# A change to a kernel

A Trainium2 kernel in raw Bass. Each change is traced through the code before it is run; then its result is given, and at the end why.

## The inputs

From the reference program:

~~~python
kernel_name = 'mk_adaln_attn_ffn_d1_seqx_r4_608ff7'
~~~

The reference program's inputs, by name, type and shape:

~~~text
x: float32 [64, 64, 512]
itok_B_0_7: int32 [64]
itok_B_0_6: int32 [64]
L0_cond_weights: float32 [8, 64, 64]
L0_attn_Wq: float32 [512, 2048]
L0_attn_Wk: float32 [512, 2048]
L0_attn_Wv: float32 [512, 2048]
L0_attn_Wb: float32 [512, 16]
L0_attn_bb: float32 [16]
L0_attn_Wg: float32 [512, 2048]
L0_attn_Wo: float32 [2048, 512]
L0_attn_qconv_w: float32 [2048, 4]
L0_attn_qconv_b: float32 [2048]
L0_attn_kconv_w: float32 [2048, 4]
L0_attn_kconv_b: float32 [2048]
L0_attn_qn_w: float32 [128]
L0_attn_qn_b: float32 [128]
L0_attn_kn_w: float32 [128]
L0_attn_kn_b: float32 [128]
L0_cond2_W: float32 [512, 512]
L0_cond2_A: float32 [8, 16, 512]
L0_cond2_Bm: float32 [8, 512, 16]
L0_cond2_scalings: float32 [8]
L0_ffn_weight: float32 [512, 512]
L0_ffn_bias: float32 [512]
~~~

## The kernel

This version passes the check below. Parts that the changes do not touch are left out, as marked.

~~~python
from contextlib import ExitStack
import concourse.bass as bass
from concourse import mybir
F32 = mybir.dt.float32
F32R = mybir.dt.float32r
BF16 = mybir.dt.bfloat16
I32 = mybir.dt.int32
ALU = mybir.AluOpType
ACT = mybir.ActivationFunctionType
AX = mybir.AxisListType
P = 128
LN_EPS = 1e-5
FFN_EPS = 1e-8
QB = 127.0
ROUND = 1.5 * 2.0**23
SLOT_TILES = {
    0: ([("z", 0, None, 0), ("o", -1, 2, 0)], [("o", -1, 2, 1), ("bt", 0, None, 0)]),
    1: ([("o", -1, 2, 2)], [("o", -1, 2, 3)]),
# ... lines 19 to 47 stand in the diff
    B, L, D = x.shape
    H = Wb.shape[1]
    DK = Wq.shape[1] // H
    KC = D // P
    TOK = B * L
    GROUP = 512
    GROUPS = TOK // GROUP
    HT = GROUP // P
    ROWS = GROUP // L
    SET = 4
    SETS = H // SET
    UNITS = GROUPS * H
    HALF = GROUP // 2
    HROWS = ROWS // 2
# ... lines 62 to 68 stand in the diff
    w_heads = {n: w.rearrange("(k p) (h c) -> h p k c", p=P, c=P) for n, w in (("q", Wq), ("k", Wk), ("g", Wg))}
    wv_parts = Wv.rearrange("(k p) (s c) -> s k p c", p=P, s=SETS)
    wo_rows = Wo.rearrange("(h p) d -> h p d", p=P)
    keep_rows = nc.dram_tensor("keep_rows", [H, TOK], F32).ap()
    parts = {n: nc.dram_tensor(f"parts_{n}", [H, P, 2, 512], F32).ap() for n in "qkgvo"}
    parts_w2 = nc.dram_tensor("parts_w2", [KC, P, 2, 512], F32).ap()
    gamma_row = nc.dram_tensor("gamma_row", [D], F32).ap()
    with ExitStack() as ctx:
        def sb(name, shape, dt=F32):
# ... lines 78 to 83 left out
        w_big = {n: sb(f"w{n}", [P, 2, KC, D], F32R) for n in "ov"}
# ... lines 85 to 87 left out
        acc = sb("acc", [P, 2, HT, D])
# ... lines 89 to 91 left out
        c_ = {n: sb(f"c_{n}", [P, C_RING, GROUP]) for n in "qk"}
        sq = {n: sb(f"sq_{n}", [P, 2, GROUP]) for n in "qk"}
        rstd = sb("rstd", [P, GROUP])
        r_parts = sb("r_parts", [P, GROUP], F32R)
        keep = sb("keep", [P, 2, HALF])
        decay = sb("decay", [P, HALF])
# ... lines 98 to 107 stand in the diff
        xam_hi, xam_lo = sb("xam_hi", [P, HALF], F32R), sb("xam_lo", [P, HALF], F32R)
        x2_hi, x2_lo = sb("x2_hi", [P, KC, HALF], F32R), sb("x2_lo", [P, KC, HALF], F32R)
        wb = sb("wb", [P, 2 * KC * H + P - H], F32R)
        ident = sb("ident", [P, P])
        ident_bf = sb("ident_bf", [P, P], BF16)
# ... lines 113 to 116 left out
        conv = sb("conv", [P, 2, H, 5])
        ln = {"q": sb("ln_q", [P, 3]), "k": sb("ln_k", [P, 3])}
        bb_col = sb("bb_col", [H, 1])
        ad_scale = sb("ad_scale", [P, B])
# ... lines 121 to 126 left out
        st = sb("st", [P, 12, HT])
        pj_a, pj_b = bank("pj_a"), bank("pj_b")
        cen = {"q": bank("cen_q"), "k": bank("cen_k")}
        var = bank("var")
        m0 = bank("m0")
# ... lines 132 to 146 stand in the diff
            tap0_q tap0_k tap_q tap_k silu_q silu_k shi_q shi_k slo_q slo_k gated
            sq_q sq_k cc_q cc_k seed newton_a newton_b rr r_hi r_split n_q n_k aff_q aff_k
            scanned og_odd oghi oglo ht_hi beta_done keep_done x2_hi xam_mul xam_hi xam_lo ssq absmax small
            row_seed qa qb quant biased scaled""".split()
# ... lines 151 to 160 stand in the diff
            if 0 <= U - 3 < UNITS:
                ring_order.append(("pv", U - 3, 0))
        ring_no = {t: n for n, t in enumerate(ring_order)}
        def ring_bank(kind, n, t):
            return ring[ring_no[kind, n, t] % 2]
        def made(kind, n, t=0):
            no = ring_no[kind, n, t]
            return S[f"ring_mm{no % 2}"], no // 2 + 1
        def taken(kind, n, t=0):
            no = ring_no[kind, n, t]
            return S[f"ring_free{no % 2}"], no // 2 + 1
        def made_sem(kind, n, t=0):
            return made(kind, n, t)[0]
        def taken_sem(kind, n, t=0):
            return taken(kind, n, t)[0]
        def split_blocks(U):
            if U < 0:
                return [("q", 0), ("k", 0), ("g", 0)]
            own = [(n, U + 1) for n in "qkg"] if U + 1 < H else []
            return own[:1] + SPLIT_PARTS.get(U, []) + own[1:]
        split_order = [b for U in range(-1, H + 3) for b in split_blocks(U)]
        split_no = {b: n for n, b in enumerate(split_order)}
# ... lines 183 to 186 left out
        def block_both(name, n):
            if name in "qkg":
                return w_both[name][:].rearrange("p t k c -> p t (k c)").bitcast(F32)
            return w_big[name][:, :, n % 4, :].bitcast(F32)
        def block_src(name, n):
            if name in "qkg":
# ... lines 193 to 199 stand in the diff
        def rows8(ap):
            return ap.rearrange("p (b t) -> p b t", t=L)
        def even_odd(ap, b):
            return ap.rearrange("p (i b t) -> p b i t", b=2, t=L)[:, b]
        ctx.enter_context(nc.allow_non_contiguous_dma(reason="small columns, loaded once"))
        block = ctx.enter_context(nc.Block())
        @block.sync
        def _(sp):
            def save(name, n):
                sp.dma_start(parts[name][n], block_both(name, n)).then_inc(S[f"saved_{name}"], 16)
            def load_raw(block_):
                name, n = block_
# ... lines 212 to 221 stand in the diff
                if g:
                    sp.wait_ge(*made("cond", g - 1, HT - 1))
                for b in range(ROWS):
                    subj = sp.value_load(subj_row[0:1, bass.ds(g * ROWS + b, 1)], min_val=0, max_val=cond_w.shape[0] - 1)
                    at = L * (b % 2)
# ... lines 227 to 249 left out
            def load_o(s, part):
                if part == 0:
                    if s % SETS:
                        sp.wait_ge(*made("o", s - 1, HT - 1))
                    else:
# ... lines 255 to 260 stand in the diff
                    if g == 0:
# ... lines 262 to 311 stand in the diff
                if first or U < H + 3:
# ... lines 313 to 320 stand in the diff
                    load_head("q", U + 1)
                    load_head("k", U + 1)
                if 0 <= U - 1 < UNITS:
# ... lines 324 to 331 stand in the diff
                    sp.dma_start(bias_b, ffn_b.rearrange("(o d) -> o d", o=1).broadcast_to([P, D])).then_inc(S["rows_in"], 16)
                if h == 8 and 1 <= g < GROUPS:
                    for part in range(SET):
# ... lines 335 to 351 stand in the diff
            G = nc.gpsimd
            pool.memset(ident[:], 0.0).then_inc(S["setup_pool"], 1)
            pool.memset(cond_pair[:], 0.0).then_inc(S["setup_pool"], 1)
            pool.memset(wb[:].bitcast(F32), 0.0).then_inc(S["setup_pool"], 1)
# ... lines 356 to 373 left out
                G.tensor_tensor(lo, raw_slot(name, no), hi.bitcast(F32), ALU.subtract).then_inc(S["w_split"], 1)
# ... lines 375 to 388 left out
            def add_bias(g, t):
                if g == 0 and t == 0:
                    pool.wait_ge(S["rows_in"], 32)
                pool.wait_ge(*made("x2", g, t))
                a = acc[:, g % 2, t, :]
                G.tensor_tensor(a, a, bias_b, ALU.add).then_inc(S["biased"], 1)
            for b in split_blocks(-1):
                split_lo(b)
            for U in range(SLOTS):
# ... lines 398 to 408 left out
                for b in blocks:
                    if b[0] in "kg":
# ... lines 411 to 418 stand in the diff
            V = nc.vector
            count = [0]
            def step(ins):
                count[0] += 1
                ins.then_inc(S["setup_dve"], 1)
                dve.wait_ge(S["setup_dve"], count[0])
# ... lines 425 to 436 left out
            for j in range(4):
                step(V.tensor_scalar(pick[:, j, :], ones, signs[:, j, :], 0.0, ALU.mult, ALU.add))
            dve.wait_ge(S["wb_in"], 16)
# ... lines 440 to 485 stand in the diff
                                ring_bank("cond", g, t)[:].rearrange("p (k c) -> p k c", k=KC),
                                ht_hi[:, :, t * P:(t + 1) * P].bitcast(F32), ALU.subtract).then_inc(taken_sem("cond", g, t), 1)
            def keep_row(g):
# ... lines 489 to 496 stand in the diff
                dve.wait_ge(*made("bt", g))
                V.tensor_copy(beta_tok[:].rearrange("p i h -> p (i h)"), ring_bank("bt", g, 0)[:, 0:HT * H]
                              ).then_inc(taken_sem("bt", g), 1)
# ... lines 500 to 516 left out
                V.tensor_tensor(x2_lo[:, :, cols], ring_bank("x2", g, t)[:].rearrange("p (k c) -> p k c", k=KC),
                                x2_hi[:, :, cols].bitcast(F32), ALU.subtract).then_inc(taken_sem("x2", g, t), 1)
# ... lines 519 to 522 left out
                V.tensor_tensor(rows8(xam[:]), rows8(ring_bank("xa", g, i)[:, 0:HALF]), sc.broadcast_to([P, HROWS, L]),
                                ALU.mult).then_inc(taken_sem("xa", g, i), 1)
# ... lines 525 to 555 left out
            def quantize(g, t):
                no = HT * g + t + 1
                a = hb[:, t % 2, :]
                V.tensor_scalar(a, a, st[:, 7, t:t + 1], QB, ALU.mult, ALU.min).then_inc(S["qa"], 1)
                dve.wait_ge(S["qa"], no)
                V.tensor_scalar(a, a, -QB, ROUND, ALU.max, ALU.add).then_inc(S["qb"], 1)
# ... lines 562 to 569 stand in the diff
                dve.wait_ge(*made("f", g, t))
                if g == 0 and t == 0:
                    dve.wait_ge(S["rows_in"], 32)
# ... lines 573 to 576 left out
                a = acc[:, g % 2, t, :]
                V.tensor_tensor(a, a, bank_[:], ALU.add).then_inc(taken_sem("f", g, t), 1)
            def take(U, at):
# ... lines 580 to 585 stand in the diff
                        beta_columns(n)
                    elif kind == "v":
# ... lines 588 to 653 left out
            for U in range(SLOTS):
# ... lines 655 to 675 left out
                if 0 <= U - 3 < UNITS:
                    gate_out(U - 3)
# ... lines 678 to 686 stand in the diff
                act.wait_ge(S[f"raw_in{no % RAW_SLOTS}"], 16 * (no // RAW_SLOTS + 1))
                if name in "qkg":
                    if n:
                        act.wait_ge(S[f"proj_{name}"], n)
                        act.wait_ge(S[f"saved_{name}"], 16 * n)
                else:
                    if n >= SET:
                        act.wait_ge(*made(name, n // SET - 1, HT - 1))
                        act.wait_ge(S[f"saved_{name}"], 16 * (n // SET * SET))
                    elif name == "o":
                        act.wait_ge(S["w2_out"], 64)
                A.activation(block_tile(name, n)[0], raw_slot(name, no), ACT.Identity).then_inc(S["w_hi_done"], 1)
# ... lines 699 to 703 left out
            def beta_rows(g):
                act.wait_ge(*made("z", g))
# ... lines 706 to 713 stand in the diff
                if t > 1:
                    act.wait_ge(*made("h", g, t - 2))
                elif g:
                    act.wait_ge(*made("h", g - 1, t + 2))
# ... lines 718 to 720 left out
            def dense_out(g, t):
                bank_ = ring_bank("h", g, t)
                act.wait_ge(*made("h", g, t))
                if t > 1:
                    act.wait_ge(S["quant"], HT * g + t - 1)
# ... lines 726 to 734 stand in the diff
            def row_seed(g, p):
                pair = slice(2 * p, 2 * p + 2)
                act.wait_ge(S["small"], SMALL * (PAIRS * g + p) + 1)
                A.activation(st[:, 3, pair], st[:, 2, pair], ACT.Abs_reciprocal_sqrt).then_inc(S["row_seed"], 1)
            def turned(g, t):
# ... lines 740 to 753 stand in the diff
                        x2_high(n, t)
                    elif kind == "h":
# ... lines 756 to 789 left out
            def gate(u):
# ... lines 791 to 793 left out
                A.activation(gt[:, u % GT_RING, :], pj["g"][:], ACT.Silu).then_inc(S["gated"], 1)
            def gated_hi(u):
                act.wait_ge(*taken("pv", u))
                act.wait_ge(S["og_odd"], u + 1)
# ... lines 798 to 807 stand in the diff
                    squares("q", U - 1)
# ... lines 809 to 842 left out
        def _(pe):
            T = nc.tensor
            def three(psum, pairs, start=True, stop=True):
                last = None
                for n, (lh, ll, rh, rl) in enumerate(pairs):
                    for m, (a, b) in enumerate(((lh, rh), (lh, rl), (ll, rh))):
# ... lines 849 to 878 stand in the diff
                    pe.wait_ge(S[f"ring_free{no % 2}"], no // 2)
# ... lines 880 to 888 left out
            def make_z(g):
                pe.wait_ge(*taken("cond", g, HT - 1))
                free_bank("z", g)
                three(ring_bank("z", g, 0)[:], [(wb[:, 2 * H * k:2 * H * k + P], wb[:, 2 * H * k + H:2 * H * k + H + P],
                                                 ht_hi[:, k, :], ht_lo[:, k, :]) for k in range(KC)]
                      ).then_inc(made_sem("z", g), 1)
            def make_beta_columns(g):
# ... lines 896 to 902 stand in the diff
                if t == 0:
                    if s < SETS:
                        pe.wait_ge(S["w_split"], split_no["v", s * SET + 3] + 1)
# ... lines 906 to 923 left out
            def turn_x2(g, t):
                pe.wait_ge(*taken("o", SETS * g + SETS - 1, t))
                free_bank("x2", g, t)
                for k in range(KC):
                    mm = T.transpose(ring_bank("x2", g, t)[:, k * P:(k + 1) * P], acc[:, g % 2, t, k * P:(k + 1) * P], ident[:])
                mm.then_inc(made_sem("x2", g, t), 1)
            def adapter_down(g, i):
                pe.wait_ge(*taken("x2", g, 2 * i + 1))
                free_bank("xa", g, i)
# ... lines 933 to 944 stand in the diff
            def turn_xq(g, t):
                pe.wait_ge(S["quant"], HT * g + t + 1)
                free_bank("xqt", g, t)
                for k in range(KC):
                    mm = T.transpose(ring_bank("xqt", g, t)[:].bitcast(BF16)[:, k * P:(k + 1) * P],
                                     xq[:, t % 2, k * P:(k + 1) * P], ident_bf[:])
                mm.then_inc(made_sem("xqt", g, t), 1)
            def ffn(g, t):
                pe.wait_ge(*taken("xqt", g, t))
                free_bank("f", g, t)
                for k in range(KC):
# ... lines 956 to 965 stand in the diff
                        make_beta_columns(n)
                    elif kind == "v":
# ... lines 968 to 1035 left out
            def attend(u):
# ... lines 1037 to 1040 left out
                for b in range(ROWS):
                    at, cols = L * (b % 2), slice(b // 2 * L, (b // 2 + 1) * L)
                    mm = T.matmul((ring_bank("pv", u, 0), m0)[b % 2][:, cols], v[at:at + L, s % 2, b // 2, j * P:(j + 1) * P],
                                  decay[at:at + L, cols], start=True, stop=True)
# ... lines 1045 to 1050 stand in the diff
                    project("k", U)
                if U % 2 == 0 and 2 <= U <= UNITS:
# ... lines 1053 to 1090 left out
~~~

## The check

Each version is built for the chip and then run in the instruction-level simulator with its race detector on. The run must end, and the outputs must be finite and agree with the reference within bounds. A version can fail by a data race, a semaphore race, a deadlock, NaN or inf, wrong values, a read of memory that it has not written, or a refusal by the build. The simulator fills memory that was never written with NaN and refuses most reads of bytes that still belong to an earlier tile. The race detector takes semaphore waits and drains, with what follows from them, as order. Queue order serves between TensorE's matmuls and transposes, except in the row-tile case below; on another engine it does not order a compute instruction's write after an earlier compute instruction's read, whatever the distance. It also counts as data races, when nothing orders them, two engines on one PSUM bank and 32-partition quadrant, reads included; two matmuls from different row tiles of one tiling mode into one bank and quadrant; and two Pool instructions in which different Q7 cores both read or both write the same 16 partitions, the cores being counted from each operand's start partition. A wait on an engine's compute instruction covers its earlier compute instructions. Most reads of SBUF or PSUM bytes last written under another tensor's name are refused, padding included.

## Change 1, to the kernel above

~~~diff
--- before.py
+++ after.py
@@ -19,29 +19,52 @@
     2: ([("v", 0, 0, 0)], [("v", 0, 0, 1)]),
     3: ([("v", 0, 0, 2), ("v", 0, 0, 3)], [("o", -1, 3, 0)]),
     4: ([("o", -1, 3, 1)], [("o", -1, 3, 2), ("o", -1, 3, 3)]),
-    5: ([("x2", -1, None, 0), ("v", 0, 1, 0), ("x2", -1, None, 1)], [("xa", -1, None, 0), ("v", 0, 1, 1)]),
-    6: ([("h", -1, None, 0)], [("x2", -1, None, 2), ("h", -1, None, 1), ("x2", -1, None, 3)]),
-    7: ([("v", 0, 1, 2), ("small", -1, None, 0), ("xa", -1, None, 1)],
-        [("v", 0, 1, 3), ("quant", -1, None, 0), ("quant", -1, None, 1), ("h", -1, None, 2)]),
-    8: ([("xqt", -1, None, 0), ("xqt", -1, None, 1), ("h", -1, None, 3)],
-        [("f", -1, None, 0), ("f", -1, None, 1), ("small", -1, None, 1)]),
-    9: ([("o", 0, 0, 0), ("o", 0, 0, 1), ("quant", -1, None, 2), ("quant", -1, None, 3)],
-        [("xqt", -1, None, 2), ("o", 0, 0, 2), ("xqt", -1, None, 3), ("o", 0, 0, 3)]),
-    10: ([("f", -1, None, 2), ("v", 0, 2, 0)], [("f", -1, None, 3), ("v", 0, 2, 1)]),
-    11: ([("v", 0, 2, 2)], [("v", 0, 2, 3)]),
+    5: ([("v", 0, 1, 0), ("x2", -1, None, 0)], [("v", 0, 1, 1), ("x2", -1, None, 1)]),
+    6: ([("v", 0, 1, 2), ("xa", -1, None, 0)], [("h", -1, None, 0), ("x2", -1, None, 2)]),
+    7: ([("h", -1, None, 1), ("x2", -1, None, 3), ("v", 0, 1, 3)],
+        [("small", -1, None, 0), ("xa", -1, None, 1), ("quant", -1, None, 0), ("quant", -1, None, 1)]),
+    8: ([("h", -1, None, 2), ("h", -1, None, 3), ("xqt", -1, None, 0)], [("xqt", -1, None, 1), ("small", -1, None, 1)]),
+    9: ([("o", 0, 0, 0), ("f", -1, None, 0), ("quant", -1, None, 2), ("quant", -1, None, 3), ("o", 0, 0, 1)],
+        [("o", 0, 0, 2), ("f", -1, None, 1), ("o", 0, 0, 3)]),
+    10: ([("v", 0, 2, 0), ("xqt", -1, None, 2)], [("v", 0, 2, 1), ("xqt", -1, None, 3)]),
+    11: ([("v", 0, 2, 2), ("f", -1, None, 2)], [("v", 0, 2, 3), ("f", -1, None, 3)]),
     12: ([("o", 0, 1, 0)], [("o", 0, 1, 1)]),
     13: ([("o", 0, 1, 2)], [("o", 0, 1, 3)]),
     14: ([("v", 0, 3, 0)], [("v", 0, 3, 1)]),
     15: ([("v", 0, 3, 2), ("v", 0, 3, 3)],
          [("cond", 1, None, 0), ("cond", 1, None, 1), ("cond", 1, None, 2), ("cond", 1, None, 3)]),
 }
-NO_BANK = ("small", "quant")
+FIRST_TILES = {
+    0: ([], [("ad", 0, None, 0)]),
+    1: ([("sa", 0, None, 0)], [("sb", 0, None, 0)]),
+    2: ([], [("sw", 0, None, 0)]),
+    3: ([], [("sw", 0, None, 1), ("gam", 0, None, 0)]),
+    4: ([("sw", 0, None, 2)], [("sw", 0, None, 3)]),
+    5: ([("st", 0, None, 0)], [("st", 0, None, 1)]),
+    6: ([("st", 0, None, 2)], [("st", 0, None, 3)]),
+}
+LAST_TILES = {
+    13: ([("o", 0, 1, 2)], [("o", 0, 1, 3), ("v", 0, 3, 0)]),
+    14: ([("v", 0, 3, 1)], [("v", 0, 3, 2), ("v", 0, 3, 3)]),
+    15: ([], [("o", 0, 2, 0), ("o", 0, 2, 1), ("o", 0, 2, 2)]),
+}
+END_TILES = {
+    0: ([("o", -1, 2, 3)], []),
+    3: ([("o", -1, 3, 0), ("o", -1, 3, 1), ("x2", -1, None, 0), ("o", -1, 3, 2), ("x2", -1, None, 1), ("o", -1, 3, 3)],
+        [("xa", -1, None, 0), ("h", -1, None, 0), ("x2", -1, None, 2), ("h", -1, None, 1), ("x2", -1, None, 3),
+         ("small", -1, None, 0), ("xa", -1, None, 1), ("quant", -1, None, 0), ("quant", -1, None, 1), ("h", -1, None, 2),
+         ("xqt", -1, None, 0), ("h", -1, None, 3), ("f", -1, None, 0), ("xqt", -1, None, 1), ("small", -1, None, 1),
+         ("f", -1, None, 1), ("quant", -1, None, 2), ("quant", -1, None, 3), ("xqt", -1, None, 2), ("f", -1, None, 2),
+         ("xqt", -1, None, 3), ("f", -1, None, 3)]),
+}
+NO_BANK = ("small", "quant", "ad", "gam")
 SPLIT_PARTS = {0: [("v", 0), ("v", 1)], 1: [("v", 2), ("v", 3)], 3: [("v", 4), ("v", 5)], 4: [("v", 6), ("v", 7)],
-               5: [("o", 0), ("o", 1)], 6: [("o", 2), ("o", 3)], 8: [("v", 8), ("v", 9)], 9: [("v", 10), ("v", 11)],
+               6: [("o", 0), ("o", 1)], 7: [("o", 2), ("o", 3)], 8: [("v", 8), ("v", 9)], 9: [("v", 10), ("v", 11)],
                10: [("o", 4), ("o", 5)], 11: [("o", 6), ("o", 7)], 12: [("v", 12), ("v", 13)], 13: [("v", 14), ("v", 15)],
                14: [("o", 8), ("o", 9)], 15: [("o", 10), ("o", 11)],
                18: [("o", 12), ("o", 13), ("o", 14), ("o", 15)]}
-RAW_SLOTS = 2
+RAW_SLOTS = 4
+SAVE_LAG = 3
 OG_RING, GT_RING, C_RING = 6, 4, 3
 def adaln_attn_ffn(nc, x, subjects, adapters, cond_w, Wq, Wk, Wv, Wb, bb, Wg, Wo, qconv_w, qconv_b,
                    kconv_w, kconv_b, qn_w, qn_b, kn_w, kn_b, W2, A2, B2, scalings, ffn_w, ffn_b, out):
@@ -62,7 +85,7 @@
     NAD, RANK = A2.shape[0], A2.shape[1]
     PAIRS = HT // 2
     SMALL = 10
-    SLOTS = UNITS + 11
+    SLOTS = UNITS + 4
     assert DK == P and D == 512 and NAD * RANK == P and H == 16 and L == 64 and HT == 4 and D == SET * P
     x_rows = x.rearrange("b l d -> (b l) d").rearrange("(g i p) d -> g i p d", p=P, i=HT)
     out_rows = out.rearrange("b l d -> (b l) d").rearrange("(g i p) d -> g i p d", p=P, i=HT)
@@ -98,10 +121,12 @@
         gt = sb("gt", [P, GT_RING, GROUP])
         rows_b = sb("rows_b", [P, 2, D])
         gamma_b, bias_b = rows_b[:, 0, :], rows_b[:, 1, :]
-        raw = rows_b
         tern = sb("tern", [P, KC, D], BF16)
         xq, xqt = sb("xq", [P, 2, D], BF16), sb("xqt", [P, 2, D], BF16)
         hb = sb("hb", [P, 2, D])
+        raw = [rows_b[:, 0, :], rows_b[:, 1, :], hb[:, 0, :], hb[:, 1, :]]
+        beta_row = xq[0:H].rearrange("p a d -> p (a d)").bitcast(F32)
+        keep_row_ = xqt[0:H].rearrange("p a d -> p (a d)").bitcast(F32)
         a_hi, a_lo = sb("a_hi", [P, KC, P], F32R), sb("a_lo", [P, KC, P], F32R)
         b_hi, b_lo = sb("b_hi", [P, D], F32R), sb("b_lo", [P, D], F32R)
         xam = sb("xam", [P, HALF])
@@ -132,15 +157,15 @@
         ring = [bank("ring0"), bank("ring1")]
         pj = {"q": pj_a, "k": pj_b, "g": pj_a}
         bc_banks = [{"q": var, "k": pj_b}, cen]
-        w2_src = v
-        a_src, b_src, ad_src = c_["q"][:, 0, :], c_["k"][:, 0, :], y["q"]
+        w2_src, ffn_src = acc[:, 1], v[:, 1]
+        a_src, b_src, ad_src = v[:, 0, 2, :], v[:, 0, 3, :], decay
         wb_raw = y["k"][:, 0:KC * H].rearrange("p (k c) -> p k c", k=KC)
-        junk = [gt[:, t, :] for t in range(KC)]
+        sums_out = tern[:, 0:2, :].rearrange("p k d -> p (k d)").bitcast(F32)
         ones = sq["q"][:, 0, 0:P]
-        SETUP_LOADS = 1 + KC + 4 + 4 + 1 + 2
-        SETUP_GAMMA, SETUP_TERN, SETUP_W2, SETUP_DVE = 26, 40, 48, 56
-        names = """setup_in dense_in subj_in wb_in gamma_out w2_out setup_pool setup_dve setup_act setup_pe
-            x_in cond_in raw_in0 raw_in1 keep_out keep_in0 keep_in1 rows_in out_done
+        TAB_LOADS, LATE_LOADS = 4 + 4 + 1, 1 + KC + 2
+        SETUP_DVE, LATE_GAMMA, LATE_TERN = 22, 8, 22
+        names = """tab_in late_in dense_in subj_in wb_in gamma_out w2_out setup_pool setup_dve setup_act late_dve
+            x_in cond_in raw_in0 raw_in1 raw_in2 raw_in3 keep_out keep_in0 keep_in1 rows_in out_done
             saved_q saved_k saved_g saved_v saved_o wq_in wk_in wg_in wv_in wo_in
             w_hi_done w_split ring_mm0 ring_mm1 ring_free0 ring_free1
             proj_q proj_k proj_g cen_q cen_k var scores bc_q bc_k weighed
@@ -151,10 +176,15 @@
         S = {n: sem(n) for n in names}
         def tiles_at(U, at):
             g, h = divmod(U, H)
-            if h not in SLOT_TILES:
-                return []
+            none = ([], [])
+            if g == GROUPS:
+                tiles = END_TILES.get(h, none)[at]
+            elif g == GROUPS - 1 and h in LAST_TILES:
+                tiles = LAST_TILES[h][at]
+            else:
+                tiles = SLOT_TILES[h][at] + (FIRST_TILES.get(h, none)[at] if g == 0 else [])
             return [(kind, (g + d) * SETS + s if s is not None else g + d, t)
-                    for kind, d, s, t in SLOT_TILES[h][at] if 0 <= g + d < GROUPS]
+                    for kind, d, s, t in tiles if 0 <= g + d < GROUPS]
         ring_order = [("cond", 0, t) for t in range(HT)]
         for U in range(SLOTS):
             ring_order += [t for at in range(2) for t in tiles_at(U, at) if t[0] not in NO_BANK]
@@ -193,7 +223,7 @@
                 return w_heads[name][n]
             return wv_parts[n // 4, n % 4] if name == "v" else wo_rows[n]
         def raw_slot(name, no):
-            t = raw[:, no % RAW_SLOTS, :]
+            t = raw[no % RAW_SLOTS]
             return t.rearrange("p (k c) -> p k c", k=KC) if name in "qkg" else t
         def wo_loads(kind, n):
             return 64 * (5 * n + 1 if kind == "h" else 5 * (n // SETS) - 3 + n % SETS)
@@ -212,10 +242,14 @@
                 no = split_no[block_]
                 if no >= RAW_SLOTS:
                     sp.wait_ge(S["w_split"], no - RAW_SLOTS + 1)
-                    save(*split_order[no - RAW_SLOTS])
                 sp.dma_start(raw_slot(name, no), block_src(name, n)).then_inc(S[f"raw_in{no % RAW_SLOTS}"], 16)
+                if no >= SAVE_LAG:
+                    sp.wait_ge(S["w_split"], no - SAVE_LAG + 1)
+                    save(*split_order[no - SAVE_LAG])
             def load_x(g):
-                if g > 1:
+                if g == 1:
+                    sp.wait_ge(*made("sw", 0, KC - 1))
+                elif g > 1:
                     sp.wait_ge(S["out_done"], 16 * HT * (g - 1))
                 sp.dma_start(acc[:, g % 2], x_rows[g].rearrange("i p d -> p i d")).then_inc(S["x_in"], 16)
             def load_cond(g):
@@ -255,6 +289,10 @@
                         sp.wait_ge(*made("h", s // SETS - 1, HT - 1))
                 n = (s % SETS) * SET + part
                 sp.dma_start(block_both("o", n), parts["o"][n]).then_inc(S["wo_in"], 16)
+            def load_last_w2(part):
+                if part == 0:
+                    sp.wait_ge(*made("v", GROUPS * SETS - 1, HT - 1))
+                sp.dma_start(block_both("v", part), parts_w2[part]).then_inc(S["wv_in"], 16)
             def load_w2(g, part):
                 if part == 0:
                     sp.wait_ge(*made("o", SETS * g + SETS - 1, HT - 1))
@@ -262,50 +300,49 @@
                         sp.wait_ge(S["saved_o"], 16 * H)
                         sp.wait_ge(S["w2_out"], 64)
                 sp.dma_start(block_both("o", part), parts_w2[part]).then_inc(S["wo_in"], 16)
-            for b in split_order[:RAW_SLOTS]:
-                load_raw(b)
             sp.dma_start(subj_row[:], subjects.rearrange("(o b) -> o b", o=1)).then_inc(S["subj_in"], 16)
             load_x(0)
-            sp.dma_start(w2_src[:, 1], ffn_w.rearrange("(t p) d -> p t d", p=P)).then_inc(S["dense_in"], 16)
-            sp.dma_start(w2_src[:, 0], W2.rearrange("(t p) d -> p t d", p=P)).then_inc(S["dense_in"], 16)
+            load_raw(split_order[0])
+            load_raw(split_order[1])
             sp.wait_ge(S["subj_in"], 16)
             sp.wait_ge(S["setup_pool"], 2)
             load_cond(0)
-            sp.dma_start(a_src, A2.rearrange("n r d -> (n r) d")).then_inc(S["setup_in"], 16)
-            for t in range(KC):
-                sp.dma_start(b_src[:, t * P:(t + 1) * P].rearrange("p (n r) -> p n r", n=NAD),
-                             B2[:, t * P:(t + 1) * P, :].rearrange("n o r -> o n r")).then_inc(S["setup_in"], 16)
+            for i, (cw, cb) in enumerate(((qconv_w, qconv_b), (kconv_w, kconv_b))):
+                sp.dma_start(conv[:, i, :, 0:4], cw.rearrange("(h p) t -> p h t", p=P)).then_inc(S["tab_in"], 16)
+                sp.dma_start(conv[:, i, :, 4:5], cb.rearrange("(h p o) -> p h o", p=P, o=1)).then_inc(S["tab_in"], 16)
             sp.dma_start(wb_raw, Wb.rearrange("(k p) h -> p k h", p=P)).then_inc(S["wb_in"], 16)
-            for i, (cw, cb) in enumerate(((qconv_w, qconv_b), (kconv_w, kconv_b))):
-                sp.dma_start(conv[:, i, :, 0:4], cw.rearrange("(h p) t -> p h t", p=P)).then_inc(S["setup_in"], 16)
-                sp.dma_start(conv[:, i, :, 4:5], cb.rearrange("(h p o) -> p h o", p=P, o=1)).then_inc(S["setup_in"], 16)
+            load_raw(split_order[2])
             for n, w, b in (("q", qn_w, qn_b), ("k", kn_w, kn_b)):
-                sp.dma_start(ln[n][:, 0:1], w.rearrange("(p o) -> p o", o=1)).then_inc(S["setup_in"], 16)
-                sp.dma_start(ln[n][:, 1:2], b.rearrange("(p o) -> p o", o=1)).then_inc(S["setup_in"], 16)
-            sp.dma_start(bb_col[:], bb.rearrange("(p o) -> p o", o=1)).then_inc(S["setup_in"], 16)
-            sp.dma_start(ad_src[:, 0:B].bitcast(I32), adapters.rearrange("(o b) -> o b", o=1).broadcast_to([P, B])
-                         ).then_inc(S["setup_in"], 16)
-            sp.dma_start(ad_src[:, 64:65], scalings.rearrange("(n o u) -> n o u", o=1, u=1).broadcast_to([NAD, RANK, 1])
-                         ).then_inc(S["setup_in"], 16)
-            load_raw(split_order[2])
-            sp.wait_ge(S["setup_act"], KC)
-            sp.wait_ge(S["setup_dve"], SETUP_GAMMA)
-            sp.dma_start(gamma_row.rearrange("(t p) -> p t", p=P), st[:, 1, :]).then_inc(S["gamma_out"], 16)
-            sp.wait_ge(S["setup_dve"], SETUP_W2)
-            for k in range(KC):
-                sp.dma_start(parts_w2[k], block_both("o", k)).then_inc(S["w2_out"], 16)
+                sp.dma_start(ln[n][:, 0:1], w.rearrange("(p o) -> p o", o=1)).then_inc(S["tab_in"], 16)
+                sp.dma_start(ln[n][:, 1:2], b.rearrange("(p o) -> p o", o=1)).then_inc(S["tab_in"], 16)
+            sp.dma_start(bb_col[:], bb.rearrange("(p o) -> p o", o=1)).then_inc(S["tab_in"], 16)
+            def save_out(g, t):
+                sp.wait_ge(*taken("f", g, t))
+                sp.dma_start(out_rows[g, t], acc[:, g % 2, t, :]).then_inc(S["out_done"], 16)
+            def load_late():
+                sp.dma_start(ad_src[:, 0:B].bitcast(I32), adapters.rearrange("(o b) -> o b", o=1).broadcast_to([P, B])
+                             ).then_inc(S["late_in"], 16)
+                sp.dma_start(ad_src[:, 64:65], scalings.rearrange("(n o u) -> n o u", o=1, u=1).broadcast_to([NAD, RANK, 1])
+                             ).then_inc(S["late_in"], 16)
+                sp.dma_start(a_src, A2.rearrange("n r d -> (n r) d")).then_inc(S["late_in"], 16)
+                for t in range(KC):
+                    sp.dma_start(b_src[:, t * P:(t + 1) * P].rearrange("p (n r) -> p n r", n=NAD),
+                                 B2[:, t * P:(t + 1) * P, :].rearrange("n o r -> o n r")).then_inc(S["late_in"], 16)
             for U in range(SLOTS):
                 g, h = divmod(U, H)
                 first = U < H
                 if g < GROUPS and h in (0, 4, 8, 12) and g * SETS + h // 4 >= SETS:
                     for part in range(SET):
                         load_v(g * SETS + h // 4, part)
-                if h == 2 and g >= 1 and g * SETS - 1 >= SETS:
+                if h == (1 if g == GROUPS else 2) and g > 1:
                     for part in range(SET):
                         load_o(g * SETS - 1, part)
-                if h == 5 and g >= 1:
+                if h == 5 and 1 <= g < GROUPS:
                     for part in range(SET):
                         load_w2(g - 1, part)
+                if U == UNITS - 1:
+                    for part in range(SET):
+                        load_last_w2(part)
                 if h in (10, 14) and 1 <= g < GROUPS:
                     for part in range(SET):
                         load_o(g * SETS + (h - 6) // 4, part)
@@ -313,8 +350,21 @@
                     blocks = split_blocks(U)
                     for b in blocks:
                         load_raw(b)
+                    if U == 0:
+                        load_late()
+                    elif U == 1:
+                        sp.dma_start(w2_src, W2.rearrange("(t p) d -> p t d", p=P)).then_inc(S["dense_in"], 16)
+                    elif U == 2:
+                        sp.wait_ge(S["dense_in"], 16)
+                        sp.dma_start(ffn_src, ffn_w.rearrange("(t p) d -> p t d", p=P)).then_inc(S["dense_in"], 16)
+                    elif U == 5:
+                        sp.wait_ge(*taken("sw", 0, KC - 1))
+                        for k in range(KC):
+                            sp.dma_start(parts_w2[k], block_both("o", k)).then_inc(S["w2_out"], 16)
+                        sp.wait_ge(S["late_dve"], LATE_GAMMA)
+                        sp.dma_start(gamma_row.rearrange("(t p) -> p t", p=P), st[:, 1, :]).then_inc(S["gamma_out"], 16)
                     if U == H + 2:
-                        for b in split_order[-RAW_SLOTS:]:
+                        for b in split_order[-SAVE_LAG:]:
                             sp.wait_ge(S["w_split"], split_no[b] + 1)
                             save(*b)
                 if H <= U + 1 < UNITS:
@@ -324,8 +374,8 @@
                     load_keep(U - 1)
                 if h == 0 and g < GROUPS:
                     sp.wait_ge(S["keep_done"], 2 * g + 2)
-                    sp.dma_start(keep_rows[:, g * GROUP:(g + 1) * GROUP], hb[0:H, 0, :]).then_inc(S["keep_out"], 16)
-                if h == 4 and g == 1:
+                    sp.dma_start(keep_rows[:, g * GROUP:(g + 1) * GROUP], keep_row_).then_inc(S["keep_out"], 16)
+                if U == H + 4:
                     sp.wait_ge(S["w_split"], len(split_order))
                     sp.wait_ge(S["gamma_out"], 16)
                     sp.dma_start(gamma_b, gamma_row.rearrange("(o d) -> o d", o=1).broadcast_to([P, D])).then_inc(S["rows_in"], 16)
@@ -335,17 +385,14 @@
                         load_o(g * SETS, part)
                 if H <= U + 1 < UNITS:
                     load_head("g", U + 1)
-                if h == 9 and g >= 1:
-                    for t in range(2):
-                        sp.wait_ge(*taken("f", g - 1, t))
-                        sp.dma_start(out_rows[g - 1, t], acc[:, (g - 1) % 2, t, :]).then_inc(S["out_done"], 16)
-                if h == 10 and g >= 1:
-                    for t in range(2, 4):
-                        sp.wait_ge(*taken("f", g - 1, t))
-                        sp.dma_start(out_rows[g - 1, t], acc[:, (g - 1) % 2, t, :]).then_inc(S["out_done"], 16)
+                if h in (10, 12) and 1 <= g < GROUPS:
+                    for t in range(h - 10, h - 8):
+                        save_out(g - 1, t)
                 if h == 12 and g + 1 < GROUPS:
                     load_x(g + 1)
                     load_cond(g + 1)
+            for t in range(HT):
+                save_out(GROUPS - 1, t)
             sp.wait_ge(S["out_done"], 16 * HT * GROUPS)
         @block.gpsimd
         def _(pool):
@@ -411,8 +458,11 @@
                         split_lo(b)
                 if 0 <= U - 2 < UNITS:
                     affine(U - 2)
-                if h in (5, 6) and g >= 1:
-                    for t in (2 * (h - 5), 2 * (h - 5) + 1):
+                if g == GROUPS and h == 3:
+                    for t in range(HT):
+                        add_bias(g - 1, t)
+                elif h in (6, 8) and 1 <= g < GROUPS:
+                    for t in (h - 6, h - 5):
                         add_bias(g - 1, t)
         @block.vector
         def _(dve):
@@ -440,46 +490,53 @@
             wb_pairs = wb[:, 0:2 * KC * H].rearrange("p (k t c) -> p k t c", k=KC, t=2)
             step(V.tensor_copy(wb_pairs[:, :, 0, :], wb_raw))
             step(V.tensor_tensor(wb_pairs[:, :, 1, :], wb_raw, wb_pairs[:, :, 0, :].bitcast(F32), ALU.subtract))
-            dve.wait_ge(S["setup_in"], 16 * SETUP_LOADS)
+            dve.wait_ge(S["tab_in"], 16 * TAB_LOADS)
             for n in "qk":
                 step(V.tensor_scalar(ln[n][:, 2:3], ln[n][:, 0:1], -0.5, None, ALU.mult))
-            hot = st[:, 2:4, :].rearrange("p a b -> p (a b)")
-            step(V.tensor_reduce(st[:, 4, 0:1], hot, AX.X, ALU.add))
-            step(V.tensor_copy(ad_scale[:], ad_src[:, 0:B].bitcast(I32)))
-            step(V.tensor_scalar(ad_scale[:], ad_scale[:], st[:, 4, 0:1], ad_src[:, 64:65], ALU.is_equal, ALU.mult))
-            dve.wait_ge(S["setup_act"], 4)
-            step(V.tensor_scalar(st[:, 1, :], st[:, 0, :], 1.0 / D, None, ALU.mult))
-            assert count[0] == SETUP_GAMMA
-            step(V.tensor_scalar(st[:, 5, :], st[:, 1, :], FFN_EPS, None, ALU.add))
-            step(V.reciprocal(st[:, 6, :], st[:, 5, :]))
-            for t in range(KC):
-                f = w2_src[:, 1, t, :]
-                step(V.tensor_scalar(f, f, st[:, 6, t:t + 1], ROUND, ALU.mult, ALU.add))
-            for t in range(KC):
-                f = w2_src[:, 1, t, :]
-                step(V.tensor_scalar(f, f, ROUND, 1.0, ALU.subtract, ALU.min))
-            for t in range(KC):
-                step(V.tensor_scalar((xqt, xq)[t // 2][:, t % 2, :], w2_src[:, 1, t, :], -1.0, None, ALU.max))
-            assert count[0] == SETUP_TERN
-            for k in range(KC):
-                dve.wait_ge(S["setup_pe"], k + 1)
-                bank_ = (pj_a, pj_b, cen["q"], cen["k"])[k]
-                step(V.tensor_copy(w_big["o"][:, 0, k, :], bank_[:]))
-                step(V.tensor_tensor(w_big["o"][:, 1, k, :], bank_[:], w_big["o"][:, 0, k, :].bitcast(F32), ALU.subtract))
-            assert count[0] == SETUP_W2
-            dve.wait_ge(S["setup_pe"], 5)
-            a_rows = [a[:].rearrange("p k c -> p (k c)") for a in (a_hi, a_lo)]
-            step(V.tensor_copy(a_rows[0], var[:]))
-            step(V.tensor_tensor(a_rows[1], var[:], a_rows[0].bitcast(F32), ALU.subtract))
-            dve.wait_ge(S["setup_pe"], 6)
-            step(V.tensor_copy(b_hi[:], m0[:]))
-            step(V.tensor_tensor(b_lo[:], m0[:], b_hi[:].bitcast(F32), ALU.subtract))
-            for t in range(KC):
-                dve.wait_ge(S["setup_pe"], 7 + t)
-                step(V.tensor_copy(tern[:, :, t * P:(t + 1) * P],
-                                   (ring[0], ring[1], pj_a, pj_b)[t][:].bitcast(BF16)[:, 0:D]
-                                   .rearrange("p (k c) -> p k c", k=KC)))
             assert count[0] == SETUP_DVE, count[0]
+            late = [0]
+            def late_step(ins):
+                late[0] += 1
+                ins.then_inc(S["late_dve"], 1)
+                dve.wait_ge(S["late_dve"], late[0])
+            def adapter_scales():
+                dve.wait_ge(S["late_in"], 16 * LATE_LOADS)
+                hot = st[:, 2:4, :].rearrange("p a b -> p (a b)")
+                late_step(V.tensor_reduce(st[:, 4, 0:1], hot, AX.X, ALU.add))
+                late_step(V.tensor_copy(ad_scale[:], ad_src[:, 0:B].bitcast(I32)))
+                late_step(V.tensor_scalar(ad_scale[:], ad_scale[:], st[:, 4, 0:1], ad_src[:, 64:65], ALU.is_equal, ALU.mult))
+            def split_setup(kind, t):
+                dve.wait_ge(*made(kind, 0, t))
+                bank_ = ring_bank(kind, 0, t)
+                if kind == "sw":
+                    hi, lo = w_big["o"][:, 0, t, :], w_big["o"][:, 1, t, :]
+                elif kind == "sa":
+                    hi, lo = (w[:].rearrange("p k c -> p (k c)") for w in (a_hi, a_lo))
+                else:
+                    hi, lo = b_hi[:], b_lo[:]
+                late_step(V.tensor_copy(hi, bank_[:]))
+                V.tensor_tensor(lo, bank_[:], hi.bitcast(F32), ALU.subtract).then_inc(taken_sem(kind, 0, t), 1)
+            def ternary():
+                dve.wait_ge(S["setup_act"], 4)
+                late_step(V.tensor_scalar(st[:, 1, :], st[:, 0, :], 1.0 / D, None, ALU.mult))
+                assert late[0] == LATE_GAMMA
+                late_step(V.tensor_scalar(st[:, 5, :], st[:, 1, :], FFN_EPS, None, ALU.add))
+                late_step(V.reciprocal(st[:, 6, :], st[:, 5, :]))
+                for t in range(KC):
+                    f = ffn_src[:, t, :]
+                    late_step(V.tensor_scalar(f, f, st[:, 6, t:t + 1], ROUND, ALU.mult, ALU.add))
+                for t in range(KC):
+                    f = ffn_src[:, t, :]
+                    late_step(V.tensor_scalar(f, f, ROUND, 1.0, ALU.subtract, ALU.min))
+                dve.wait_ge(*made("bt", 0))
+                dve.wait_ge(S["keep_out"], 16)
+                for t in range(KC):
+                    late_step(V.tensor_scalar((xqt, xq)[t // 2][:, t % 2, :], ffn_src[:, t, :], -1.0, None, ALU.max))
+                assert late[0] == LATE_TERN
+            def keep_ternary(t):
+                dve.wait_ge(*made("st", 0, t))
+                V.tensor_copy(tern[:, :, t * P:(t + 1) * P], ring_bank("st", 0, t)[:].bitcast(BF16)[:, 0:D]
+                              .rearrange("p (k c) -> p k c", k=KC)).then_inc(taken_sem("st", 0, t), 1)
             def cond_lo(g, t):
                 dve.wait_ge(S["ht_hi"], g * HT + t + 1)
                 V.tensor_tensor(ht_lo[:, :, t * P:(t + 1) * P],
@@ -489,8 +546,10 @@
                 dve.wait_ge(*taken("z", g))
                 if g:
                     dve.wait_ge(S["keep_out"], 16 * g)
-                row = hb[0:H, 0, :]
-                V.tensor_scalar(row, hb[0:H, 1, :], -1.0, 1.0, ALU.mult, ALU.add).then_inc(S["keep_done"], 1)
+                if g > 1:
+                    dve.wait_ge(*made("f", g - 2, HT - 1))
+                row = keep_row_
+                V.tensor_scalar(row, beta_row, -1.0, 1.0, ALU.mult, ALU.add).then_inc(S["keep_done"], 1)
                 dve.wait_ge(S["keep_done"], 2 * g + 1)
                 V.memset(rows8(row)[:, :, 0:1], 0.0).then_inc(S["keep_done"], 1)
             def beta_columns(g):
@@ -562,8 +621,8 @@
                 dve.wait_ge(S["qb"], no)
                 if t > 1:
                     dve.wait_ge(*made("xqt", g, t - 2))
-                elif g:
-                    dve.wait_ge(*made("xqt", g - 1, t + 2))
+                elif g + 1 < GROUPS:
+                    dve.wait_ge(*made("bt", g + 1))
                 V.tensor_scalar(xq[:, t % 2, :], a, ROUND, None, ALU.subtract).then_inc(S["quant"], 1)
             def scale_out(g, t):
                 bank_ = ring_bank("f", g, t)
@@ -580,6 +639,14 @@
                 for kind, n, t in tiles_at(U, at):
                     if kind == "cond":
                         cond_lo(n, t)
+                    elif kind == "ad":
+                        adapter_scales()
+                    elif kind in ("sa", "sb", "sw"):
+                        split_setup(kind, t)
+                    elif kind == "gam":
+                        ternary()
+                    elif kind == "st":
+                        keep_ternary(t)
                     elif kind == "z":
                         keep_row(n)
                     elif kind == "bt":
@@ -678,9 +745,12 @@
         @block.scalar
         def _(act):
             A = nc.scalar
-            act.wait_ge(S["dense_in"], 32)
-            for t in range(KC):
-                A.activation(junk[t], w2_src[:, 1, t, :], ACT.Abs, accum_out=st[:, 0, t:t + 1]).then_inc(S["setup_act"], 1)
+            def absolute_sums():
+                act.wait_ge(S["dense_in"], 32)
+                for t in range(KC):
+                    if t:
+                        act.wait_ge(S["setup_act"], t)
+                    A.activation(sums_out, ffn_src[:, t, :], ACT.Abs, accum_out=st[:, 0, t:t + 1]).then_inc(S["setup_act"], 1)
             def split_hi(block_):
                 name, n = block_
                 no = split_no[block_]
@@ -706,8 +776,8 @@
                 if g:
                     act.wait_ge(*made("bt", g - 1))
                 if g > 1:
-                    act.wait_ge(S["quant"], HT * (g - 1))
-                A.activation(hb[0:H, 1, :], ring_bank("z", g, 0)[0:H, :], ACT.Sigmoid, bias=bb_col[:]
+                    act.wait_ge(*made("xqt", g - 2, HT - 1))
+                A.activation(beta_row, ring_bank("z", g, 0)[0:H, :], ACT.Sigmoid, bias=bb_col[:]
                              ).then_inc(taken_sem("z", g), 1)
             def x2_high(g, t):
                 act.wait_ge(*made("x2", g, t))
@@ -726,9 +796,6 @@
                 else:
                     act.wait_ge(S["quant"], HT * g)
                     act.wait_ge(S["small"], SMALL * PAIRS * g)
-                    if g + 1 < GROUPS:
-                        act.wait_ge(S["keep_out"], 16 * (g + 2))
-                        act.wait_ge(*made("bt", g + 1))
                 A.activation(hb[:, t % 2, :], bank_[:], ACT.Square, accum_out=st[:, 0, t:t + 1]).then_inc(S["ssq"], 1)
                 act.wait_ge(S["ssq"], HT * g + t + 1)
                 A.activation(hb[:, t % 2, :], bank_[:], ACT.Identity).then_inc(taken_sem("h", g, t), 1)
@@ -740,14 +807,16 @@
                 act.wait_ge(*made("xqt", g, t))
                 if t > 1:
                     act.wait_ge(*made("f", g, t - 2))
-                elif g:
-                    act.wait_ge(*made("f", g - 1, t + 2))
+                elif g + 1 < GROUPS:
+                    act.wait_ge(S["keep_out"], 16 * (g + 2))
                 A.activation(xqt[:, t % 2, :], ring_bank("xqt", g, t)[:].bitcast(BF16)[:, 0:D], ACT.Identity
                              ).then_inc(taken_sem("xqt", g, t), 1)
             def take(U, at):
                 for kind, n, t in tiles_at(U, at):
                     if kind == "cond":
                         cond_hi(n, t)
+                    elif kind == "gam":
+                        absolute_sums()
                     elif kind == "z":
                         beta_rows(n)
                     elif kind == "x2":
@@ -798,10 +867,12 @@
                 if u >= OG_RING:
                     act.wait_ge(*made("o", (u - OG_RING) // SET, HT - 1))
                 A.activation(og_hi[:, u % OG_RING, :], gt[:, u % GT_RING, :], ACT.Identity).then_inc(S["oghi"], 1)
-            for b in split_blocks(-1):
-                split_hi(b)
+            split_hi(("q", 0))
             for t in range(HT):
                 cond_hi(0, t)
+            split_hi(("k", 0))
+            split_hi(("g", 0))
+            act.wait_ge(S["tab_in"], 16 * TAB_LOADS)
             for U in range(SLOTS):
                 blocks = split_blocks(U) if U < H + 3 else []
                 if 0 <= U - 1 < UNITS:
@@ -849,30 +920,7 @@
                         last = T.matmul(psum, a, b, start=start and n == 0 and m == 0,
                                         stop=stop and n == len(pairs) - 1 and m == 2)
                 return last
-            pe.wait_ge(S["dense_in"], 32)
-            pe.wait_ge(S["setup_in"], 16 * SETUP_LOADS)
-            pe.wait_ge(S["setup_dve"], 3)
-            for k in range(KC):
-                for t in range(KC):
-                    mm = T.transpose((pj_a, pj_b, cen["q"], cen["k"])[k][:, t * P:(t + 1) * P],
-                                     w2_src[:, 0, t, k * P:(k + 1) * P], ident[:])
-                mm.then_inc(S["setup_pe"], 1)
-            for k in range(KC):
-                mm = T.transpose(var[:, k * P:(k + 1) * P], a_src[:, k * P:(k + 1) * P], ident[:])
-            mm.then_inc(S["setup_pe"], 1)
-            for k in range(KC):
-                mm = T.transpose(m0[:, k * P:(k + 1) * P], b_src[:, k * P:(k + 1) * P], ident[:])
-            mm.then_inc(S["setup_pe"], 1)
-            pe.wait_ge(S["setup_dve"], SETUP_TERN)
-            for t in range(KC):
-                if t == 2:
-                    pe.wait_ge(S["setup_dve"], SETUP_TERN + 4)
-                src = (xqt, xq)[t // 2][:, t % 2, :]
-                for k in range(KC):
-                    mm = T.transpose((ring[0], ring[1], pj_a, pj_b)[t][:].bitcast(BF16)[:, k * P:(k + 1) * P],
-                                     src[:, k * P:(k + 1) * P], ident_bf[:])
-                mm.then_inc(S["setup_pe"], 1)
-            pe.wait_ge(S["setup_dve"], SETUP_DVE)
+            pe.wait_ge(S["setup_pool"], 2)
             def free_bank(kind, n, t=0):
                 no = ring_no[kind, n, t]
                 if no > 1:
@@ -896,7 +944,7 @@
                 pe.wait_ge(*taken("z", g))
                 free_bank("bt", g)
                 for i in range(HT):
-                    mm = T.transpose(ring_bank("bt", g, 0)[:, i * H:(i + 1) * H], hb[0:H, 1, i * P:(i + 1) * P],
+                    mm = T.transpose(ring_bank("bt", g, 0)[:, i * H:(i + 1) * H], beta_row[:, i * P:(i + 1) * P],
                                      ident[0:H, 0:H])
                 mm.then_inc(made_sem("bt", g), 1)
             def make_v(s, t):
@@ -933,12 +981,16 @@
                 three(ring_bank("xa", g, i)[:, 0:HALF], [(a_hi[:, k, :], a_lo[:, k, :], x2_hi[:, k, :], x2_lo[:, k, :])
                                                          for k in range(KC)]).then_inc(made_sem("xa", g, i), 1)
             def dense(g, t):
+                w2 = w_big["v" if g == GROUPS - 1 else "o"]
                 if t == 0:
-                    pe.wait_ge(S["wo_in"], wo_loads("h", g))
+                    if g == GROUPS - 1:
+                        pe.wait_ge(S["wv_in"], 64 * (GROUPS - 1) * SETS + 64)
+                    else:
+                        pe.wait_ge(S["wo_in"], wo_loads("h", g))
                 pe.wait_ge(S["xam_lo"], 2 * g + t // 2 + 1)
                 free_bank("h", g, t)
                 cols = slice(t % 2 * P, t % 2 * P + P)
-                three(ring_bank("h", g, t)[:], [(x2_hi[:, k, cols], x2_lo[:, k, cols], w_big["o"][:, 0, k, :], w_big["o"][:, 1, k, :])
+                three(ring_bank("h", g, t)[:], [(x2_hi[:, k, cols], x2_lo[:, k, cols], w2[:, 0, k, :], w2[:, 1, k, :])
                                                 for k in range(KC)], stop=False)
                 three(ring_bank("h", g, t)[:], [(xam_hi[:, cols], xam_lo[:, cols], b_hi[:], b_lo[:])],
                       start=False).then_inc(made_sem("h", g, t), 1)
@@ -956,10 +1008,30 @@
                     mm = T.matmul(ring_bank("f", g, t)[:], xqt[:, t % 2, k * P:(k + 1) * P], tern[:, k, :],
                                   start=(k == 0), stop=(k == KC - 1))
                 mm.then_inc(made_sem("f", g, t), 1)
+            def turn_setup(kind, t):
+                if kind == "sw":
+                    pe.wait_ge(S["dense_in"], 16)
+                elif kind == "st":
+                    pe.wait_ge(S["late_dve"], LATE_TERN)
+                else:
+                    pe.wait_ge(S["late_in"], 16 * LATE_LOADS)
+                free_bank(kind, 0, t)
+                bank_ = ring_bank(kind, 0, t)
+                for k in range(KC):
+                    cols = slice(k * P, (k + 1) * P)
+                    if kind == "st":
+                        mm = T.transpose(bank_[:].bitcast(BF16)[:, cols], (xqt, xq)[t // 2][:, t % 2, cols], ident_bf[:])
+                    elif kind == "sw":
+                        mm = T.transpose(bank_[:, cols], w2_src[:, k, t * P:(t + 1) * P], ident[:])
+                    else:
+                        mm = T.transpose(bank_[:, cols], (a_src if kind == "sa" else b_src)[:, cols], ident[:])
+                mm.then_inc(made_sem(kind, 0, t), 1)
             def make(U, at):
                 for kind, n, t in tiles_at(U, at):
                     if kind == "cond":
                         make_cond(n, t)
+                    elif kind in ("sa", "sb", "sw", "st"):
+                        turn_setup(kind, t)
                     elif kind == "z":
                         make_z(n)
                     elif kind == "bt":
@@ -1045,6 +1117,7 @@
                 mm.then_inc(made_sem("pv", u), 1)
             for t in range(HT):
                 make_cond(0, t)
+            pe.wait_ge(S["setup_dve"], SETUP_DVE)
             for U in range(SLOTS):
                 if U < UNITS:
                     project("q", U)
~~~

### Trace

1. Hunks in order.
 - Tables: `SLOT_TILES` 5 to 11 reordered; `FIRST_TILES`, `LAST_TILES` and `END_TILES` added; `SPLIT_PARTS` shifted; `RAW_SLOTS` 4, `SAVE_LAG` 3, `SLOTS` UNITS+4.
 - Buffers: `raw` is rows_b plus hb; `beta_row` lies in xq, `keep_row_` in xqt; setup sources lie in acc[:,1], v and decay; `sums_out` lies in tern.
 - Semaphores: `tab_in`, `late_in`, `late_dve`, `raw_in2/3` are new; `setup_in`, `setup_pe` are gone.
 - SP: lagged saves, late loads, last W2 into `w_big["v"]`, moved stores. Pool: add_bias slots.
 - DVE, ACT, PE: setup moved into ring tiles; waits changed around xq, xqt and hb.

2. Counts. The old `SETUP_GAMMA` of 26 followed two ln steps, three adapter steps and one gamma step, so 20 precede them, and 20+2 = 22 = `SETUP_DVE`. Late steps: ad 3, sa 4, sb 5, sw0 6, sw1 7, then gamma 8 = `LATE_GAMMA`. After that 2+4+4+4 gives 22 = `LATE_TERN`. `tab_in` gets 4+4+1 = 9 loads. `late_in` gets 2+1+4 = 7 = `1 + KC + 2`. All agree.

3. Does PE start `make_cond(0, t)` too early with only `setup_pool` 2? The second Pool increment is the `cond_pair` memset. The body of `make_cond` is left out. `at = L * (b % 2)` with a zeroed pair tile suggests block-diagonal weights that need no identity, but the printed lines do not prove it. The full setup wait `pe.wait_ge(S["setup_dve"], SETUP_DVE)` stands before slot 0.

4. Raw slots. `load_raw(no)` waits w_split no-3, so block no-4 has been read by ACT and Pool. ACT waits `raw_in{no%4}` at 16*(no//4+1). One load per slot is in flight, so no partial increments mix.

5. Can lagged saves block the splits? In U=0 the order is q1=3, v0=4, v1=5, k1=6, g1=7. Load 3 saves q0, 4 saves k0, 5 saves g0, which is what the hi splits of q1, k1 and g1 wait for. Middle trip U=2: q3=13, k3=14, g3=15. k3's hi needs k2 (11) saved, done in load 14 after its own DMA. Last trip: o12..o15 are N-4..N-1. o12's hi needs saved_o 192, hence o11 (N-5), saved in load N-2. That load waits w_split N-5, which does not include o12, and its save waits N-4, also without o12. Load N-1 then waits for o12 only in its save. The final `split_order[-SAVE_LAG:]` saves the last three. No cycle.

6. hb turns from raw slot into FFN scratch. ACT writes it in `dense_out(0,0)` at U=22. Which wait follows Pool's last raw read? `load_w2(0,0)` waits `saved_o` 16*H, whose saves wait for every w_split. The W2 DMA, PE's wo_in wait and made("h") carry that to ACT. rows_b is loaded at U=20 after `w_split` reaches the full length.

7. Late sources. a_src and b_src are v[:,0,2] and v[:,0,3], read by PE at U=1. DVE overwrites them with v tiles 2 and 3 at U=3 after made("v"), later on PE. ffn_src is v[:,1]: ACT sums finish before `setup_act` 4, DVE's steps each wait, and DVE takes v(1,0) at U=5 after them. w2_src is acc[:,1]; `load_x(1)` waits made("sw",0,3). The second dense load follows SP's wait for 16, so PE's wait for 16 has one meaning. The W2 transposes now use bank t, column block k from w2_src[:,k,tP:], the same matrix as before.

8. w_big["o"]: sw splits end at U=4. SP waits taken("sw",0,3) and writes parts_w2 at U=5. ACT's first o split at U=6 waits `w2_out` 64. A wait on DVE's last lo covers its earlier ones.

9. xq and beta_row. Ternary writes xq after made("bt",0). `beta_rows(1)` waits made("z",1), which follows the st transposes on PE. For g>1 it waits made("xqt",g-2,3). quantize(g, t<2) waits made("bt",g+1). In the last group it has no such wait; is turn_xq(g-1,2) finished? DVE already waited made("f",g-1,3) in scale_out, later on PE. Ordered.

10. xqt and keep_row_. Ternary waits `keep_out` 16. keep_row(1) follows DVE's waits for the st tiles; keep_row(g>1) waits made("f",g-2,3). turned(g, t<2) waits keep_out 16*(g+2), so the row DMA has read it. ACT's made("xqt") wait also covers older ffn reads on PE. The tile is [16, 1024] bf16, so 512 fp32, matching GROUP.

11. tern: ACT's sums write `sums_out`, DVE waits setup_act 4 before ternary, and keep_ternary covers all four column blocks. PSUM is read through bf16 views of PE transposes by DVE, which is legal.

12. FFN order in the middle group: x2_0,1, xa0, h0, x2_2, h1, x2_3, small0, xa1, quant0,1, h2, h3, xqt0, xqt1, small1, f0, quant2,3, f1, xqt2,3, f2,3. h2 needs quant0, xqt2's copy needs f0, quant2 needs xqt0: all precede. Biases at h=6 and 8 follow x2_1 and x2_3 and precede f.

13. End: could END 3 close a cycle? xqt0 needs quant0, listed after xa1; h3 needs quant1, earlier; small1 follows h3; quant3 needs xqt1, earlier. With two ring banks, xqt2 takes the bank of xqt1, freed by ACT, while f1 waits behind small1 on DVE. That resolves.

14. Weight counts: load_v gives 64*(GROUPS-1)*SETS, plus 64 for the last W2, which is `dense`'s wait. Its DMA waits made("v",last,3), at LAST slot 14. wo_in for the last o set is 5(GROUPS-1) loads, reached by load_o at END h=1. The last W2 no longer enters wo_in.

15. Early `o` tiles at LAST slot 15 need unit 11's og halves, four slots behind; pv(11) enters the ring in slot 14. The places of `gated_hi` and the lo split in the loops are left out. UNITS+4 slots use the same lag of four. The ring wait for u=14,15 needs o(2,3), at UNITS, still earlier than their pv's consumers.

16. SP at U=0: load_late stands behind saves needing w_split 5, that is q1 and v0, whose splits wait for no later SP load. DVE's adapter wait at U=0, at=1 can then be met. keep_row(0) precedes it.

17. Weighing: no printed line gives a fault. The riskiest new accesses are the xq/xqt rows, closed by the bt, keep_out, xqt and f waits, and the hb raw slots, closed by saved_o. The remaining risk is a deadlock from the hidden place of the og split, or an identity use in make_cond. The forecast is a pass.

Verdict before the run: it passes the check (chance of passing: 77 in 100).

### Result

The version deadlocked.

~~~text
DeadlockException: Deadlock detected!
simulate(): machine quiescent with 10 timeline(s) still parked — deadlock:
  Core 0: SP waits for an instruction of its own.
  Core 0: SP is stuck at I-658 (DMACopy, kernel.py:266): saved_g (Sem124) is 240 and must be >= 256. SP I-689 (DMACopy, kernel.py:239) would add 16, but comes 19 instructions after this wait, on the same engine.
  Core 0: ACT is stuck at I-12138 (EventSemaphore, just before kernel.py:863): proj_g (Sem140) is 16 and must be >= 17. PE I-17780 (Matmult, kernel.py:920) would add 1, but comes 12 instructions after I-17768, where PE is stuck; 111 more instructions would add to it.
  Core 0: PL is stuck at I-3139 (TensorScalarPtr, kernel.py:435): n_q (Sem169) is 14 and must be >= 15. DVE I-5378 (TensorTensor, kernel.py:706) would add 1, but comes 3 instructions after I-5373, where DVE is stuck; 113 more instructions would add to it.
  Core 0: DVE is stuck at I-5373 (TensorTensor, kernel.py:572): ring_mm1 (Sem135) is 29 and must be >= 30. PE I-17793 (Matmult, kernel.py:920) would add 1, but comes 24 instructions after I-17768, where PE is stuck; 263 more instructions would add to it.
  Core 0: PE is stuck at I-17768 (EventSemaphore, just befor
~~~

## Trying a fix

SP waits at I-658 for `saved_g` at 256, that is 16*H, and has 240: fifteen g blocks are saved. Its own I-689 is the missing save. With `SAVE_LAG = 3`, a block is saved by the third load after it. After ("g", 15), slot 15 loads only o10 and o11, so its save comes with o12 in slot 18. SP wants the saved g weights earlier, for `load_head("g", U + 1)` at U = 15; the waiting line itself is left out. At the old lag of two, o11 made that save. The PE, ACT, Pool and DVE lines show likely followers; PE's own is cut. The q and k saves come in time, by g15 or earlier and by o11. A repair must save g15 once, ahead of that wait in slot 15. Doing so directly leaves lag and split order alone.

~~~diff
--- before.py
+++ after.py
@@ -244,5 +244,5 @@
                     sp.wait_ge(S["w_split"], no - RAW_SLOTS + 1)
                 sp.dma_start(raw_slot(name, no), block_src(name, n)).then_inc(S[f"raw_in{no % RAW_SLOTS}"], 16)
-                if no >= SAVE_LAG:
+                if no >= SAVE_LAG and split_order[no - SAVE_LAG] != ("g", H - 1):
                     sp.wait_ge(S["w_split"], no - SAVE_LAG + 1)
                     save(*split_order[no - SAVE_LAG])
@@ -351,4 +351,7 @@
                     for b in blocks:
                         load_raw(b)
+                    if U == H - 1:
+                        sp.wait_ge(S["w_split"], split_no["g", H - 1] + 1)
+                        save("g", H - 1)
                     if U == 0:
                         load_late()
~~~

The last g save now stands after o11's load and before the head loads of slot 15, so `saved_g` reaches 256. Its `w_split` wait is the one that the old two-slot ring made before loading o11. The o12 load skips this block, so no save is repeated, and all other saves keep their places. What remains is a second fault later on: the FFN order, the shortened end, or hidden og and head lines. Chance of passing: 69 in 100.

The patched version passed the check.

The run confirms that the missing save was the fault; the patched version was not run on a chip. The patch cures it and keeps the four raw slots and the lag of three elsewhere. It gives up the lag for g15 alone: SP now waits for that split before the q and k head loads too, which do not need it. No other pause in the printed load order calls for a mend.

## Why change 1 failed

The deciding rule comes from the message and the code: SP cannot pass a wait that only its own later instruction meets. The Trainium skill's page on debugging hangs names unsatisfiable semaphore waits as a cause, so a chip would hang too (not run). Before the change, `save(*split_order[no - RAW_SLOTS])` with two slots kept this save ahead of the head loads.

The trace in hindsight. Step 5 went wrong. It ran blocks 3 to 7, slot 2 and N-4..N-1, then wrote "No cycle". It checked the saves against the hi splits on ACT and the `w_split` waits of the loads and saves, but not against SP's own waits for saved blocks. The pause between o11 in slot 15 and o12 in slot 18 was not visited, nor was `if H <= U + 1 < UNITS:` with `load_head`, which begins in slot 15 and likely refills the tile that still holds g15.

The printed `SPLIT_PARTS` has entries 15 and 18 but none for 16 or 17. With `SAVE_LAG = 3`, three blocks stay unsaved after slot 15: g15, o10, o11. Only g15 is wanted before the loads resume, and the patched version saves just that one early. Step 5's own arithmetic for q3=13 and for o12..o15 is correct.

Step 17 put the remaining deadlock risk in the og split or an identity use; the message shows neither. Its forecast of a pass was false and rested on step 5's "No cycle".

To carry over. When a change lets saves trail loads by more blocks, list which blocks stay unsaved wherever the load sequence pauses, and check every wait for them that comes before the next load, on the same queue or on an engine that this queue must wait for.
